# First version of a fused recommendation tower: hand-synchronised embedding gather, pairwise kernel products and a three-layer MLP over four batch tiles

A Trainium2 kernel in raw Bass, reviewed for correctness before it was run.

## The reference

~~~python
import numpy as np
import jax
import jax.numpy as jnp
def _softmax(x, axis=-1):
    return jax.nn.softmax(x, axis=axis)
def _gelu(x):
    return jax.nn.gelu(x, approximate=True)
def _silu(x):
    return jax.nn.silu(x)
def _sigmoid(x):
    return jax.nn.sigmoid(x)
def _layernorm(x, axis=-1, eps=1e-05):
    m = jnp.mean(x, axis=axis, keepdims=True)
    v = jnp.var(x, axis=axis, keepdims=True)
    return (x - m) / jnp.sqrt(v + eps)
def _scatter_add(tgt, idx, src, axis=0):
    return tgt.at[idx].add(src)
def _segment_sum(src, seg, n):
    return jax.ops.segment_sum(src, seg, n)
kernel_name = 'mk_dlrm_tower_d1_rec_r8_60fe41'
def setup_inputs(seed: int=0):
    np.random.seed(seed)
    _w = jnp.asarray
    def _rec_inputs():
        import jax
        import jax.numpy as jnp
        _tk = jax.random.key(seed)
        dense_ctx = jax.random.normal(jax.random.fold_in(_tk, 190), (512, 16), jnp.float32)
        ids = jnp.stack([jax.random.randint(jax.random.fold_in(_tk, 200 + f), (512,), 0, v, jnp.int32) for f, v in enumerate([12500, 12500, 12500, 125000, 1000, 12500, 1250, 1000, 1250, 1250, 12500, 1000, 1250, 125000, 125000, 1000, 1000, 12500, 12500, 1000, 12500, 1000, 1250, 1000, 1250, 1250, 1250, 1000, 1000, 1250, 1000, 1000])], axis=1)
        tbl_0 = 0.05 * jax.random.normal(jax.random.fold_in(_tk, 500 + 0), (12500, 64), jnp.float32)
        tbl_1 = 0.05 * jax.random.normal(jax.random.fold_in(_tk, 500 + 1), (12500, 64), jnp.float32)
        tbl_2 = 0.05 * jax.random.normal(jax.random.fold_in(_tk, 500 + 2), (12500, 64), jnp.float32)
        tbl_3 = 0.05 * jax.random.normal(jax.random.fold_in(_tk, 500 + 3), (125000, 64), jnp.float32)
        tbl_4 = 0.05 * jax.random.normal(jax.random.fold_in(_tk, 500 + 4), (1000, 64), jnp.float32)
        tbl_5 = 0.05 * jax.random.normal(jax.random.fold_in(_tk, 500 + 5), (12500, 64), jnp.float32)
        tbl_6 = 0.05 * jax.random.normal(jax.random.fold_in(_tk, 500 + 6), (1250, 64), jnp.float32)
        tbl_7 = 0.05 * jax.random.normal(jax.random.fold_in(_tk, 500 + 7), (1000, 64), jnp.float32)
        tbl_8 = 0.05 * jax.random.normal(jax.random.fold_in(_tk, 500 + 8), (1250, 64), jnp.float32)
        tbl_9 = 0.05 * jax.random.normal(jax.random.fold_in(_tk, 500 + 9), (1250, 64), jnp.float32)
        tbl_10 = 0.05 * jax.random.normal(jax.random.fold_in(_tk, 500 + 10), (12500, 64), jnp.float32)
        tbl_11 = 0.05 * jax.random.normal(jax.random.fold_in(_tk, 500 + 11), (1000, 64), jnp.float32)
        tbl_12 = 0.05 * jax.random.normal(jax.random.fold_in(_tk, 500 + 12), (1250, 64), jnp.float32)
        tbl_13 = 0.05 * jax.random.normal(jax.random.fold_in(_tk, 500 + 13), (125000, 64), jnp.float32)
        tbl_14 = 0.05 * jax.random.normal(jax.random.fold_in(_tk, 500 + 14), (125000, 64), jnp.float32)
        tbl_15 = 0.05 * jax.random.normal(jax.random.fold_in(_tk, 500 + 15), (1000, 64), jnp.float32)
        tbl_16 = 0.05 * jax.random.normal(jax.random.fold_in(_tk, 500 + 16), (1000, 64), jnp.float32)
        tbl_17 = 0.05 * jax.random.normal(jax.random.fold_in(_tk, 500 + 17), (12500, 64), jnp.float32)
        tbl_18 = 0.05 * jax.random.normal(jax.random.fold_in(_tk, 500 + 18), (12500, 64), jnp.float32)
        tbl_19 = 0.05 * jax.random.normal(jax.random.fold_in(_tk, 500 + 19), (1000, 64), jnp.float32)
        tbl_20 = 0.05 * jax.random.normal(jax.random.fold_in(_tk, 500 + 20), (12500, 64), jnp.float32)
        tbl_21 = 0.05 * jax.random.normal(jax.random.fold_in(_tk, 500 + 21), (1000, 64), jnp.float32)
        tbl_22 = 0.05 * jax.random.normal(jax.random.fold_in(_tk, 500 + 22), (1250, 64), jnp.float32)
        tbl_23 = 0.05 * jax.random.normal(jax.random.fold_in(_tk, 500 + 23), (1000, 64), jnp.float32)
        tbl_24 = 0.05 * jax.random.normal(jax.random.fold_in(_tk, 500 + 24), (1250, 64), jnp.float32)
        tbl_25 = 0.05 * jax.random.normal(jax.random.fold_in(_tk, 500 + 25), (1250, 64), jnp.float32)
        tbl_26 = 0.05 * jax.random.normal(jax.random.fold_in(_tk, 500 + 26), (1250, 64), jnp.float32)
        tbl_27 = 0.05 * jax.random.normal(jax.random.fold_in(_tk, 500 + 27), (1000, 64), jnp.float32)
        tbl_28 = 0.05 * jax.random.normal(jax.random.fold_in(_tk, 500 + 28), (1000, 64), jnp.float32)
        tbl_29 = 0.05 * jax.random.normal(jax.random.fold_in(_tk, 500 + 29), (1250, 64), jnp.float32)
        tbl_30 = 0.05 * jax.random.normal(jax.random.fold_in(_tk, 500 + 30), (1000, 64), jnp.float32)
        tbl_31 = 0.05 * jax.random.normal(jax.random.fold_in(_tk, 500 + 31), (1000, 64), jnp.float32)
        _rk = jax.random.fold_in(_tk, 7)
        W_top1 = 0.0606339 * jax.random.normal(jax.random.fold_in(_tk, 801), (272, 512), jnp.float32)
        W_top2 = 0.0441942 * jax.random.normal(jax.random.fold_in(_tk, 802), (512, 256), jnp.float32)
        W_top3 = 0.0625 * jax.random.normal(jax.random.fold_in(_tk, 803), (256, 1), jnp.float32)
        b_top1 = jnp.zeros((512,), jnp.float32)
        b_top2 = jnp.zeros((256,), jnp.float32)
        return (dense_ctx, ids, tbl_0, tbl_1, tbl_2, tbl_3, tbl_4, tbl_5, tbl_6, tbl_7, tbl_8, tbl_9, tbl_10, tbl_11, tbl_12, tbl_13, tbl_14, tbl_15, tbl_16, tbl_17, tbl_18, tbl_19, tbl_20, tbl_21, tbl_22, tbl_23, tbl_24, tbl_25, tbl_26, tbl_27, tbl_28, tbl_29, tbl_30, tbl_31, W_top1, b_top1, W_top2, b_top2, W_top3)
    dense_ctx, ids, tbl_0, tbl_1, tbl_2, tbl_3, tbl_4, tbl_5, tbl_6, tbl_7, tbl_8, tbl_9, tbl_10, tbl_11, tbl_12, tbl_13, tbl_14, tbl_15, tbl_16, tbl_17, tbl_18, tbl_19, tbl_20, tbl_21, tbl_22, tbl_23, tbl_24, tbl_25, tbl_26, tbl_27, tbl_28, tbl_29, tbl_30, tbl_31, W_top1, b_top1, W_top2, b_top2, W_top3 = _rec_inputs()
    def _L0_rec_setup():
        import jax, jax.numpy as jnp
        import numpy as np
        EMB_DIM = 64
        NUM_FIELDS = 32
        NUM_PAIRS = NUM_FIELDS * (NUM_FIELDS - 1) // 2
        D1 = 256
        BATCH = 256
        key = jax.random.key(seed)
        k1, k2, k3 = jax.random.split(key, 3)
        feat_emb = jax.random.normal(k1, (BATCH, NUM_FIELDS, EMB_DIM), dtype=jnp.float32)
        lim_k = float(np.sqrt(6.0 / (EMB_DIM + EMB_DIM)))
        kernel = jax.random.uniform(k2, (EMB_DIM, NUM_PAIRS, EMB_DIM), minval=-lim_k, maxval=lim_k, dtype=jnp.float32)
        lim_w = float(np.sqrt(6.0 / (NUM_PAIRS + D1)))
        W = jax.random.uniform(k3, (D1, NUM_PAIRS), minval=-lim_w, maxval=lim_w, dtype=jnp.float32)
        b = jnp.zeros((D1,), dtype=jnp.float32)
        return {'feat_emb': feat_emb, 'kernel': kernel, 'W': W, 'b': b}
    _L0_rec_all = _L0_rec_setup()
    _L0_rec_in = {k: v for k, v in _L0_rec_all.items() if k in ('kernel', 'W', 'b')}
    del _L0_rec_all
    return {'dense_ctx': dense_ctx, 'ids': ids, 'tbl_0': tbl_0, 'tbl_1': tbl_1, 'tbl_2': tbl_2, 'tbl_3': tbl_3, 'tbl_4': tbl_4, 'tbl_5': tbl_5, 'tbl_6': tbl_6, 'tbl_7': tbl_7, 'tbl_8': tbl_8, 'tbl_9': tbl_9, 'tbl_10': tbl_10, 'tbl_11': tbl_11, 'tbl_12': tbl_12, 'tbl_13': tbl_13, 'tbl_14': tbl_14, 'tbl_15': tbl_15, 'tbl_16': tbl_16, 'tbl_17': tbl_17, 'tbl_18': tbl_18, 'tbl_19': tbl_19, 'tbl_20': tbl_20, 'tbl_21': tbl_21, 'tbl_22': tbl_22, 'tbl_23': tbl_23, 'tbl_24': tbl_24, 'tbl_25': tbl_25, 'tbl_26': tbl_26, 'tbl_27': tbl_27, 'tbl_28': tbl_28, 'tbl_29': tbl_29, 'tbl_30': tbl_30, 'tbl_31': tbl_31, 'W_top1': W_top1, 'b_top1': b_top1, 'W_top2': W_top2, 'b_top2': b_top2, 'W_top3': W_top3, 'L0_rec_kernel': _L0_rec_in['kernel'], 'L0_rec_W': _L0_rec_in['W'], 'L0_rec_b': _L0_rec_in['b']}
def reference(dense_ctx, ids, tbl_0, tbl_1, tbl_2, tbl_3, tbl_4, tbl_5, tbl_6, tbl_7, tbl_8, tbl_9, tbl_10, tbl_11, tbl_12, tbl_13, tbl_14, tbl_15, tbl_16, tbl_17, tbl_18, tbl_19, tbl_20, tbl_21, tbl_22, tbl_23, tbl_24, tbl_25, tbl_26, tbl_27, tbl_28, tbl_29, tbl_30, tbl_31, W_top1, b_top1, W_top2, b_top2, W_top3, L0_rec_kernel, L0_rec_W, L0_rec_b):
    import jax
    import jax.numpy as jnp
    def _L0_rec_ref(feat_emb, kernel, W, b):
        import jax, jax.numpy as jnp
        import numpy as np
        EMB_DIM = 64
        NUM_FIELDS = 32
        NUM_PAIRS = NUM_FIELDS * (NUM_FIELDS - 1) // 2
        D1 = 256
        BATCH = 256
        num_fields = feat_emb.shape[1]
        rows, cols = np.triu_indices(num_fields, k=1)
        p = feat_emb[:, rows, :]
        q = feat_emb[:, cols, :]
        pij = jnp.einsum('bpe,dpe,bpd->bp', p, kernel, q)
        return pij @ W.T + b
    e = jnp.stack([tbl_0[ids[:, 0]], tbl_1[ids[:, 1]], tbl_2[ids[:, 2]], tbl_3[ids[:, 3]], tbl_4[ids[:, 4]], tbl_5[ids[:, 5]], tbl_6[ids[:, 6]], tbl_7[ids[:, 7]], tbl_8[ids[:, 8]], tbl_9[ids[:, 9]], tbl_10[ids[:, 10]], tbl_11[ids[:, 11]], tbl_12[ids[:, 12]], tbl_13[ids[:, 13]], tbl_14[ids[:, 14]], tbl_15[ids[:, 15]], tbl_16[ids[:, 16]], tbl_17[ids[:, 17]], tbl_18[ids[:, 18]], tbl_19[ids[:, 19]], tbl_20[ids[:, 20]], tbl_21[ids[:, 21]], tbl_22[ids[:, 22]], tbl_23[ids[:, 23]], tbl_24[ids[:, 24]], tbl_25[ids[:, 25]], tbl_26[ids[:, 26]], tbl_27[ids[:, 27]], tbl_28[ids[:, 28]], tbl_29[ids[:, 29]], tbl_30[ids[:, 30]], tbl_31[ids[:, 31]]], axis=1)
    z = _L0_rec_ref(e, L0_rec_kernel, L0_rec_W, L0_rec_b)
    z = z.reshape(z.shape[0], -1)
    h = jnp.concatenate([z, dense_ctx], axis=1)
    h = jnp.maximum(h @ W_top1 + b_top1, 0.0)
    h = jnp.maximum(h @ W_top2 + b_top2, 0.0)
    y = h @ W_top3
    return y
_drawn_inputs = setup_inputs
def setup_inputs(seed=0):
    import zlib
    import numpy as np
    out = dict(_drawn_inputs(seed))
    spreads = {'b_top1': (0.0, 0.1), 'b_top2': (0.0, 0.1), 'L0_rec_b': (0.0, 0.1)}
    factors = {'tbl_0': 3.303,
     'tbl_1': 3.068,
     'tbl_2': 3.264,
     'tbl_3': 3.445,
     'tbl_4': 3.634,
     'tbl_5': 3.196,
     'tbl_6': 3.033,
     'tbl_7': 3.08,
     'tbl_8': 3.29,
     'tbl_9': 2.954,
     'tbl_10': 3.424,
     'tbl_11': 3.242,
     'tbl_12': 3.258,
     'tbl_13': 3.309,
     'tbl_14': 3.125,
     'tbl_15': 3.443,
     'tbl_16': 3.553,
     'tbl_17': 3.222,
     'tbl_18': 3.258,
     'tbl_19': 2.949,
     'tbl_20': 3.085,
     'tbl_21': 3.588,
     'tbl_22': 3.633,
     'tbl_23': 3.117,
     'tbl_24': 3.357,
     'tbl_25': 3.181,
     'tbl_26': 3.339,
     'tbl_27': 3.3,
     'tbl_28': 3.416,
     'tbl_29': 3.548,
     'tbl_30': 3.248,
     'tbl_31': 3.337}
    for name, (base, spread) in spreads.items():
        noise = np.random.default_rng([zlib.crc32(name.encode()), seed]).standard_normal(out[name].shape)
        drawn = base * np.exp(spread * noise) if base else spread * noise
        out[name] = jnp.asarray(drawn.astype(out[name].dtype))
    for name, factor in factors.items():
        out[name] = (out[name] * factor).astype(out[name].dtype)
    return out
~~~

## The kernel

A first version; none has passed the check yet.

The kernel gathers 32 embeddings per row, forms the 496 outer-product pair scores with a resident kernel matrix, and runs the projection and MLP on 128-row tiles. Even and odd fields share the columns of `k_sb` in opposite partition halves, with zeroed halves in `emb_t` selecting the right one. TensorE makes the pair projections, VectorE multiplies them by the embeddings, and VectorE and ScalarE split the sums about four to one. Semaphores are pre-seeded with `SEED`, so waits that look one or two tiles back need no special case, and the tail of each even tile runs between units of the odd tile that follows.

~~~python
from contextlib import ExitStack
import concourse.bass as bass
from concourse import mybir
FIELDS, DIM = 32, 64
PAIRS = FIELDS * (FIELDS - 1) // 2
PAIR_SPLIT = 4
PBLOCK = PAIRS // PAIR_SPLIT
BATCH, ROWS = 512, 128
TILES = BATCH // ROWS
STEPS = TILES // 2
D1, CTX, H1, H2 = 256, 16, 512, 256
KCHUNK = 32 * DIM
def first_column(j):
    return (j // 2) * (j // 2 - 1) * DIM if j % 2 == 0 else (j // 2) ** 2 * DIM
KCOLS = first_column(FIELDS + 1)
KCHUNKS = KCOLS // KCHUNK
def cut_units():
    units = []
    for j in range(1, FIELDS):
        cuts = [(0, j)] if j <= 24 else [(0, (j + 1) // 2), ((j + 1) // 2, j - (j + 1) // 2)]
        units += [(j, i, n, max(1, round(n * 0.2))) for i, n in cuts]
    return units
UNITS_OF = cut_units()
UNITS = len(UNITS_OF)
SEED = 2 * UNITS
DVE_SUMS = UNITS - 1
PRODUCT_BUFFERS = 4
TAIL_STAGES = 5
TAIL_AFTER = (14, 18, 22, 26, 30)
def starts_pair(u):
    j, i0, *_ = UNITS_OF[u]
    return i0 == 0 and j == max(1, j // 2 * 2)
def last_unit(pair):
    return max(u for u, (j, *_) in enumerate(UNITS_OF) if j // 2 <= pair)
def build(nc, tables, ids, k_cols, w_pairs, b_pairs, ctx_t, w1, b1, w2, b2, w3, y):
    f32, i32 = mybir.dt.float32, mybir.dt.int32
    ALU, ACT, AX = mybir.AluOpType, mybir.ActivationFunctionType, mybir.AxisListType
    ctx = ExitStack()
    with ctx:
        def sb(name, shape, dt=f32):
            return ctx.enter_context(nc.sbuf_tensor(name, shape, dt))
        def sem(name):
            return ctx.enter_context(nc.semaphore(name))
        k_sb = sb("k_sb", [128, KCOLS])
        rows_id = [sb(f"rows_id{h}", [ROWS, FIELDS], i32) for h in range(2)]
        emb = [sb(f"emb{h}", [ROWS, FIELDS * DIM]) for h in range(2)]
        emb_t = [[sb(f"emb_t{s}{p}", [128, ROWS]) for p in range(2)] for s in range(2)]
        product = [sb(f"product{g}", [ROWS, 24, DIM]) for g in range(PRODUCT_BUFFERS)]
        pij = [sb(f"pij{h}", [ROWS, PAIRS]) for h in range(2)]
        pij_t = sb("pij_t", [PBLOCK, PAIR_SPLIT, ROWS])
        z_t = sb("z_t", [128, D1 // 128, ROWS])
        h1_t = sb("h1_t", [128, H1 // 128, ROWS])
        h2_t = sb("h2_t", [128, H2 // 128, ROWS])
        y_row = sb("y_row", [1, BATCH])
        ident = sb("ident", [128, 128])
        w_pairs_sb = sb("w_pairs_sb", [PBLOCK, PAIR_SPLIT, D1])
        b_pairs_sb = sb("b_pairs_sb", [128, D1 // 128])
        ctx_sb = [sb(f"ctx_sb{h}", [CTX, ROWS]) for h in range(2)]
        w1z_sb = sb("w1z_sb", [128, D1 // 128, H1])
        w1c_sb = sb("w1c_sb", [CTX, H1])
        b1_sb = sb("b1_sb", [128, H1 // 128])
        w2_sb = sb("w2_sb", [128, H1 // 128, H2])
        b2_sb = sb("b2_sb", [128, H2 // 128])
        w3_sb = sb("w3_sb", [128, H2 // 128])
        t_ps = [ctx.enter_context(nc.psum_tensor(f"t_ps{p}", [ROWS, 24, DIM], f32)) for p in range(2)]
        emb_ps = ctx.enter_context(nc.psum_tensor("emb_ps", [128, 512], f32))
        tail_ps = ctx.enter_context(nc.psum_tensor("tail_ps", [128, 512], f32))
        ids_loaded = [sem(f"ids_loaded{h}") for h in range(2)]
        ctx_loaded = [sem(f"ctx_loaded{h}") for h in range(2)]
        gathered = [[sem(f"gathered{h}_{m}") for m in range(FIELDS // 2)] for h in range(2)]
        k_loaded = [sem(f"k_loaded{c}") for c in range(KCHUNKS)]
        weights_loaded = sem("weights_loaded")
        zeroed = sem("zeroed")
        ident_ready = sem("ident_ready")
        emb_in_psum = sem("emb_in_psum")
        emb_t_ready = sem("emb_t_ready")
        t_ready = sem("t_ready")
        product_ready = sem("product_ready")
        act_summed = sem("act_summed")
        dve_summed = sem("dve_summed")
        tail_mm = sem("tail_mm")
        tail_out = sem("tail_out")
        y_stored = sem("y_stored")
        gathers_begun = sem("gathers_begun")
        context_free = sem("context_free")
        WEIGHTS = [(w_pairs_sb[:, :, :], w_pairs), (b_pairs_sb[:, :], b_pairs),
                   (w1z_sb[:, :, :], w1[0:D1, :].rearrange("(c p) o -> p c o", p=128)),
                   (w1c_sb[:, :], w1[D1:D1 + CTX, :]), (b1_sb[:, :], b1),
                   (w2_sb[:, :, :], w2.rearrange("(c p) o -> p c o", p=128)),
                   (b2_sb[:, :], b2), (w3_sb[:, :], w3)]
        block = ctx.enter_context(nc.Block())
        @block.sync
        def _(sp):
            with sp.Fori(0, STEPS) as step:
                for h in range(2):
                    first_row = sp.snap((step * 2 + h) * ROWS)
                    sp.wait_ge(product_ready, SEED + (step * 2 + h - 1) * UNITS)
                    sp.dma_start(rows_id[h][:, :], ids[bass.ds(first_row, ROWS), :])\
                      .then_inc(ids_loaded[h], 16)
                    sp.wait_ge(tail_mm, SEED + (step * 2 + h - 2) * TAIL_STAGES + 3)
                    sp.sem_inc(context_free, 1)
                    sp.dma_start(ctx_sb[h][:, :], ctx_t[:, bass.ds(first_row, ROWS)])\
                      .then_inc(ctx_loaded[h], 16)
            sp.wait_ge(tail_out, SEED + TILES * TAIL_STAGES)
            sp.dma_start(y, y_row[:, :]).then_inc(y_stored, 16)
            sp.wait_ge(y_stored, 16)
        @block.gpsimd
        def _(pool):
            pool.memset(ident[:, :], 0.0).then_inc(ident_ready, 1)
            pool.wait_ge(ident_ready, 1)
            pool.affine_select(out=ident[:, :], in_=ident[:, :], compare_op=ALU.not_equal, fill=1.0,
                               base=0, pattern=[[-1, 128]], channel_multiplier=1).then_inc(ident_ready, 1)
            with pool.Fori(0, STEPS) as step:
                for h in range(2):
                    pool.wait_ge(product_ready, SEED + (step * 2 + h - 1) * UNITS)
                    pool.wait_ge(ids_loaded[h], (step + 1) * 16)
                    pool.sem_inc(gathers_begun, 1)
                    for f in range(FIELDS):
                        pool.indirect_dma_start(
                            emb[h][:, f * DIM:(f + 1) * DIM], None, tables[f],
                            bass.IndirectOffsetOnAxis(rows_id[h][:, f:f + 1], 0),
                        ).then_inc(gathered[h][f // 2], 16)
        @block.tensor
        def _(pe):
            pe.wait_ge(ident_ready, 2)
            pe.wait_ge(zeroed, 4)
            def transpose_fields(step, h, m):
                pe.wait_ge(gathered[h][m], (step + 1) * 32)
                pe.wait_ge(emb_t_ready, SEED + (step * 2 + h) * (FIELDS // 2) + m)
                pe.transpose(emb_ps[:, 0:ROWS], emb[h][:, 2 * m * DIM:(2 * m + 2) * DIM],
                             ident[:, :]).then_inc(emb_in_psum, 1)
            def tail(step, h, stage):
                pe.wait_ge(tail_out, SEED + (step * 2 + h) * TAIL_STAGES + stage)
                if stage == 0:
                    pe.wait_ge(dve_summed, SEED + (step * 2 + h + 1) * DVE_SUMS)
                    pe.wait_ge(act_summed, SEED + (step * 2 + h + 1) * UNITS)
                    for c in range(PAIR_SPLIT):
                        done = pe.transpose(tail_ps[0:PBLOCK, c * ROWS:(c + 1) * ROWS],
                                            pij[h][:, c * PBLOCK:(c + 1) * PBLOCK], ident[:, :])
                if stage == 1:
                    pe.wait_ge(weights_loaded, 16 * len(WEIGHTS))
                    for o in range(D1 // 128):
                        for c in range(PAIR_SPLIT):
                            done = pe.matmul(tail_ps[:, o * ROWS:(o + 1) * ROWS],
                                             w_pairs_sb[:, c, o * 128:(o + 1) * 128], pij_t[:, c, :],
                                             start=c == 0, stop=c == PAIR_SPLIT - 1)
                if stage == 2:
                    pe.wait_ge(ctx_loaded[h], (step + 1) * 16)
                    for o in range(H1 // 128):
                        for c in range(D1 // 128):
                            pe.matmul(tail_ps[:, o * ROWS:(o + 1) * ROWS],
                                      w1z_sb[:, c, o * 128:(o + 1) * 128], z_t[:, c, :],
                                      start=c == 0, stop=False)
                        done = pe.matmul(tail_ps[:, o * ROWS:(o + 1) * ROWS],
                                         w1c_sb[:, o * 128:(o + 1) * 128], ctx_sb[h][:, :],
                                         start=False, stop=True)
                if stage == 3:
                    for o in range(H2 // 128):
                        for c in range(H1 // 128):
                            done = pe.matmul(tail_ps[:, o * ROWS:(o + 1) * ROWS],
                                             w2_sb[:, c, o * 128:(o + 1) * 128], h1_t[:, c, :],
                                             start=c == 0, stop=c == H1 // 128 - 1)
                if stage == 4:
                    for c in range(H2 // 128):
                        done = pe.matmul(tail_ps[0:1, 0:ROWS], w3_sb[:, c:c + 1], h2_t[:, c, :],
                                         start=c == 0, stop=c == H2 // 128 - 1)
                done.then_inc(tail_mm, 1)
            with pe.Fori(0, STEPS) as step:
                for h in range(2):
                    transpose_fields(step, h, 0)
                    for u, (j, i0, n, _) in enumerate(UNITS_OF):
                        if starts_pair(u):
                            if j // 2 + 1 < FIELDS // 2:
                                transpose_fields(step, h, j // 2 + 1)
                            pe.wait_ge(emb_t_ready, SEED + (step * 2 + h) * (FIELDS // 2) + j // 2 + 1)
                        at = first_column(j) + i0 * DIM
                        for c in range(at // KCHUNK, (at + n * DIM - 1) // KCHUNK + 1):
                            pe.wait_ge(k_loaded[c], 16)
                        pe.wait_ge(product_ready, SEED + (step * 2 + h) * UNITS + u - 1)
                        for a in range(0, n, 8):
                            w = min(8, n - a)
                            done = pe.matmul(t_ps[u % 2][:, a:a + w, :], emb_t[j // 2 % 2][j % 2][:, :],
                                             k_sb[:, at + a * DIM:at + (a + w) * DIM], start=True, stop=True)
                        done.then_inc(t_ready, 1)
                        if h == 1 and u in TAIL_AFTER:
                            tail(step, 0, TAIL_AFTER.index(u))
                for stage in range(TAIL_STAGES):
                    tail(step, 1, stage)
        @block.vector
        def _(dve):
            for s in range(2):
                for p in range(2):
                    dve.memset(emb_t[s][p][(1 - p) * DIM:(2 - p) * DIM, :], 0.0).then_inc(zeroed, 1)
            def sum_products(step, h, u):
                j, i0, n, by_act = UNITS_OF[u]
                if u == 0:
                    return
                dve.wait_ge(product_ready, SEED + (step * 2 + h) * UNITS + u + 1)
                q = j * (j - 1) // 2 + i0
                dve.tensor_reduce(pij[h][:, q:q + n - by_act],
                                  product[(h * UNITS + u) % PRODUCT_BUFFERS][:, 0:n - by_act, :], AX.X, ALU.add)\
                   .then_inc(dve_summed, 1)
            with dve.Fori(0, STEPS) as step:
                for h in range(2):
                    dve.wait_ge(tail_mm, SEED + (step * 2 + h - 2) * TAIL_STAGES + 1)
                    for u, (j, i0, n, _) in enumerate(UNITS_OF):
                        dve.wait_ge(t_ready, SEED + (step * 2 + h) * UNITS + u + 1)
                        dve.wait_ge(act_summed, SEED + (step * 2 + h) * UNITS + u + 1 - PRODUCT_BUFFERS)
                        before = u - PRODUCT_BUFFERS + (u < PRODUCT_BUFFERS)
                        dve.wait_ge(dve_summed, SEED + (step * 2 + h) * DVE_SUMS + before)
                        dve.tensor_tensor(
                            product[(h * UNITS + u) % PRODUCT_BUFFERS][:, 0:n, :], t_ps[u % 2][:, 0:n, :],
                            emb[h][:, i0 * DIM:(i0 + n) * DIM].rearrange("p (i e) -> p i e", e=DIM),
                            ALU.mult).then_inc(product_ready, 1)
                        if u > 0:
                            sum_products(step, h, u - 1)
                    sum_products(step, h, UNITS - 1)
        @block.scalar
        def _(act):
            for s in (product_ready, act_summed, dve_summed, t_ready, emb_t_ready, tail_mm, tail_out):
                act.nop().then_inc(s, SEED)
            for c in range(KCHUNKS):
                act.dma_start(k_sb[:, c * KCHUNK:(c + 1) * KCHUNK],
                              k_cols[:, c * KCHUNK:(c + 1) * KCHUNK]).then_inc(k_loaded[c], 16)
            for to, of in WEIGHTS:
                act.dma_start(to, of).then_inc(weights_loaded, 16)
            def copy_fields(step, h, m):
                tile = step * 2 + h
                act.wait_ge(emb_in_psum, tile * (FIELDS // 2) + m + 1)
                if m >= 2:
                    act.wait_ge(t_ready, SEED + tile * UNITS + last_unit(m - 2) + 1)
                else:
                    act.wait_ge(t_ready, SEED + (tile - 1) * UNITS + last_unit(m - 2 + FIELDS // 2) + 1)
                act.copy(emb_t[m % 2][0][0:DIM, :], emb_ps[0:DIM, 0:ROWS])
                act.copy(emb_t[m % 2][1][DIM:2 * DIM, :], emb_ps[DIM:2 * DIM, 0:ROWS])\
                   .then_inc(emb_t_ready, 1)
            def sum_products(step, h, u):
                j, i0, n, by_act = UNITS_OF[u]
                act.wait_ge(product_ready, SEED + (step * 2 + h) * UNITS + u + 1)
                q = j * (j - 1) // 2 + i0
                for i in range(n - by_act, n):
                    terms = product[(h * UNITS + u) % PRODUCT_BUFFERS][:, i, :]
                    done = act.activation(terms, terms, ACT.Copy,
                                          accum_out=pij[h][:, q + i:q + i + 1])
                done.then_inc(act_summed, 1)
            def tail(step, h, stage):
                act.wait_ge(tail_mm, SEED + (step * 2 + h) * TAIL_STAGES + stage + 1)
                if stage == 0:
                    done = act.copy(pij_t[:, :, :].rearrange("q c b -> q (c b)"), tail_ps[0:PBLOCK, :])
                if stage == 1:
                    act.wait_ge(weights_loaded, 16 * len(WEIGHTS))
                    for o in range(D1 // 128):
                        done = act.activation(z_t[:, o, :], tail_ps[:, o * ROWS:(o + 1) * ROWS],
                                              ACT.Identity, bias=b_pairs_sb[:, o:o + 1])
                if stage == 2:
                    for o in range(H1 // 128):
                        done = act.activation(h1_t[:, o, :], tail_ps[:, o * ROWS:(o + 1) * ROWS],
                                              ACT.Relu, bias=b1_sb[:, o:o + 1])
                if stage == 3:
                    for o in range(H2 // 128):
                        done = act.activation(h2_t[:, o, :], tail_ps[:, o * ROWS:(o + 1) * ROWS],
                                              ACT.Relu, bias=b2_sb[:, o:o + 1])
                if stage == 4:
                    done = act.copy(y_row[:, bass.ds((step * 2 + h) * ROWS, ROWS)], tail_ps[0:1, 0:ROWS])
                done.then_inc(tail_out, 1)
            with act.Fori(0, STEPS) as step:
                for h in range(2):
                    copy_fields(step, h, 0)
                    for u, (j, i0, n, _) in enumerate(UNITS_OF):
                        if starts_pair(u) and j // 2 + 1 < FIELDS // 2:
                            copy_fields(step, h, j // 2 + 1)
                        sum_products(step, h, u)
                        if h == 1 and u in TAIL_AFTER:
                            tail(step, 0, TAIL_AFTER.index(u))
                for stage in range(TAIL_STAGES):
                    tail(step, 1, stage)
def kernel(dense_ctx, ids, W_top1, b_top1, W_top2, b_top2, W_top3, L0_rec_kernel, L0_rec_W, L0_rec_b,
           **tbl):
    import numpy as np
    import concourse.bacc as bacc
    from concourse.bass_utils import run_bass_kernel_spmd
    def columns(v):
        return np.ascontiguousarray(np.asarray(v).reshape(-1, 128).T)
    i, j = np.triu_indices(FIELDS, k=1)
    number = {(int(a), int(b)): p for p, (a, b) in enumerate(zip(i, j))}
    order = [number[a, b] for b in range(FIELDS) for a in range(b)]
    kern = np.asarray(L0_rec_kernel)[:, order, :].reshape(DIM, PAIRS * DIM)
    k_cols = np.zeros((128, KCOLS), kern.dtype)
    for f in range(1, FIELDS):
        at, q, half = first_column(f), f * (f - 1) // 2 * DIM, f % 2 * DIM
        k_cols[half:half + DIM, at:at + f * DIM] = kern[:, q:q + f * DIM]
    w_pairs = np.asarray(L0_rec_W)[:, order].T.reshape(PAIR_SPLIT, PBLOCK, D1).transpose(1, 0, 2)
    arrays = {f"tbl_{f}": np.asarray(tbl[f"tbl_{f}"]) for f in range(FIELDS)}
    arrays |= {
        "ids": np.asarray(ids), "k_cols": k_cols, "w_pairs": np.ascontiguousarray(w_pairs),
        "b_pairs": columns(L0_rec_b), "ctx_t": np.ascontiguousarray(np.asarray(dense_ctx).T),
        "w1": np.asarray(W_top1), "b1": columns(b_top1), "w2": np.asarray(W_top2),
        "b2": columns(b_top2), "w3": columns(W_top3),
    }
    nc = bacc.Bacc("TRN2", target_bir_lowering=False, num_devices=1)
    given = {name: nc.dram_tensor(name, a.shape, mybir.dt.from_np(a.dtype), kind="ExternalInput").ap()
             for name, a in arrays.items()}
    y = nc.dram_tensor("y", (1, BATCH), mybir.dt.float32, kind="ExternalOutput").ap()
    tables = [given.pop(f"tbl_{f}") for f in range(FIELDS)]
    build(nc, tables, *given.values(), y)
    got = run_bass_kernel_spmd(nc, [arrays], core_ids=[0])
    return got.results[0]["y"].reshape(BATCH, 1)
~~~

## The check

The check is the build for the chip, then a run in the instruction-level simulator with its race detector on. The run must end, and the outputs must be finite and agree with the reference within bounds. The ways it can end:

A. it passes
B. a data race: two accesses to the same memory (SBUF, PSUM or DRAM) that nothing orders, a PSUM bank conflict among them
C. a semaphore race: a wait that different increments can meet, or an increment or clear that is not ordered with a wait and can change what the wait sees
D. deadlock or hang: instructions wait on each other for ever, whether the build finds the cycle, the simulator stops, or the run times out
E. NaN or inf turns up in an output or on the way
F. wrong values: finite, but they differ from the reference by more than the check allows
G. a read of memory that was never written or still holds another tile's data, or an access out of bounds
H. the build refuses the kernel: no space, an operand or instruction that the hardware rules do not allow, or a check of the builder such as low-precision accumulation
I. the chip stops the program with an error

## The review, before the run

**Constants.** There are 24 + 7·2 = 38 units, so `DVE_SUMS` is 37 and `SEED` is 76. `KCOLS` is 16384, in 8 chunks. SBUF use is about 140 KB per partition. PSUM is 3 + 3 + 1 + 1 = 8 banks, exactly full. Each 8-block matmul fills one bank.

**Seeds.** The lowest seeded wait is 76 − 38 = 38, so no threshold is negative. PE cannot increment `t_ready` before `emb_t_ready` reaches 77, and that needs an ACT copy issued after all the seeding `nop`s. Every DVE increment of a seeded semaphore follows `t_ready`, so no foreign increment overtakes a seed. `emb_in_psum` is unseeded and its wait carries no `SEED`. The highest seeded count is 228.

**`t_ps`.** PE waits for `product_ready` at `u - 1`, which means unit u−2 was consumed. 38 is even, so the parity holds across tiles. DVE reads three banks while PE writes the other three.

**`product`.** The index `(h * UNITS + u) % PRODUCT_BUFFERS` stays continuous because 76 is a multiple of 4.
- The ACT wait is global unit − 3, so unit g−4 is done.
- For the DVE count, u=0 gives −3 (unit 34 of the previous tile), u=3 gives 0 (its unit 37) and u=4 gives 0 (unit 0 has no DVE sum). All are exact.
- The in-place ACT columns and the columns DVE reduces are disjoint.
- DVE's own read-after-write is covered by its wait on `product_ready`.

**`emb_t` and `emb_ps`.** A copy for m waits until the last unit of pair m−2 has been multiplied, or the matching pair of the previous tile. PE's next transpose waits for the preceding copy. Only the second of the two copies increments; that is enough because ScalarE is strict FIFO. The zero halves are written once, PE waits for `zeroed` 4, and ACT never touches them.

**`emb` and `rows_id`.** The reload for tile t waits for `SEED + (t-1)*38`, so every product of tile t−2 is done, and behind it every transpose and gather. DVE has no `gathered` wait, but unit j reads fields below j. PE had already waited for those pairs before it signalled `t_ready`. The two gathers on one semaphore are only awaited at their full sum, 32 then 64.

**Tail.** PE stage s waits for all earlier `tail_out`, and ACT waits for the matching `tail_mm`. Accumulation groups run one after another in the bank, so a later start clears no open group.
- `pij[h]` is rewritten only after stage 0 of tile t−2. ACT inherits that order through `product_ready`.
- `ctx_sb` waits for stage 2 of tile t−2, which is `+ 3`.
- `weights_loaded` is awaited at 128, the full total.

**Deadlock.** Stage 0 of the even tile needs only sums of the finished tile. At u=14, ACT sums unit 14 and then waits for `tail_mm`, which PE issues after matmul 14. PE at u=18 needs only ACT's work after u=14. SP's order of ids then context blocks nothing: tile 2 context waits for 79, reached at u=22 of tile 1.

**Layout and numerics.** Even fields end at block 240 and odd fields at 256, and the host zero-fills the rest, so zero times NaN cannot occur. `order` sorts pairs by (j, i) for both kernel and W, matching `q = j*(j-1)//2 + i0`. The 124-row blocks match the transposes. Biases and `w3` are laid out by `columns`. All arithmetic is fp32.

**Least trust.** The builder forms cannot be closed from the text alone:
- `nop().then_inc(s, SEED)` adds 76, while the Trainium skill's front page states compute increments as 1.
- A matmul writes a 3-D `t_ps` slice from a 2-D `k_sb` slice with equal element counts.
- `tensor_reduce` takes axis and op by position.
- `accum_out` must overwrite its destination rather than add to it.

After those comes reliance on a last instruction's increment covering earlier ones on the same engine. The Trainium skill's PSUM page supports this: matmuls complete in program order and the ScalarE queue is FIFO.

Chances: A 66%, B 8%, C 5%, D 3%, E 1%, F 4%, G 2%, H 10%, I 1%.

Forecast: A.

## The result

The version passed the check.

## Why

The run ended, its values agreed with the reference, and the race detector reported nothing. No earlier try and no run with a part left out is shown. The mechanisms below come from counting in the code, and every slip named is not run.

**Seeds.** `act.nop().then_inc(s, SEED)` adds 76 before ACT reaches its first copy. PE's first product needs `emb_t_ready` at 77, so it needs that copy. No DVE or PE increment of a seeded semaphore can therefore arrive before its seed. A seed below 38 would have made the SP and Pool wait at `SEED + (0 - 1) * UNITS` negative.

**Product ring.** The slot is `product[(h * UNITS + u) % PRODUCT_BUFFERS]`. Two tiles make 76 units, a multiple of 4, so the ring also closes over the loop. With plain `u % PRODUCT_BUFFERS` it would break, because 38 % 4 is 2. Unit 0 of an odd tile would then land on unit 36's slot, while the `act_summed` and `dve_summed` waits count only the sums up to unit 34, and no other wait shows DVE's own sum of unit 36 complete.

**DVE sum count.** Unit 0 has no DVE sum, so a tile has 37. The term `before = u - PRODUCT_BUFFERS + (u < PRODUCT_BUFFERS)` corrects for this. At u = 0 it gives −3, which means 34 sums of the previous tile, ending with unit 34. Without the correction, −4 would stop at unit 33, although DVE's own `product_ready` waits in `sum_products` would still cover its read of the slot.

**PSUM.** PE waits for `SEED + (step * 2 + h) * UNITS + u - 1` before it rewrites `t_ps[u % 2]`, so unit u − 2 has been read. Each half fills three whole banks, so the two engines are never in one of these banks at the same time. In `tail_ps`, PE waits for every earlier `tail_out`, and each accumulation group ends before the next one starts in that bank.

**Gathers.** DVE reads `emb[h]` with no `gathered` wait of its own. The units of field j read fields below j. PE has passed `pe.wait_ge(gathered[h][m], (step + 1) * 32)` for those pairs before it raises `t_ready`. The reload waits until all products of tile t − 2 are done, so the first trip's 32 has been reached before the second trip adds to it.

**Scores.** DVE's wait at `SEED + (step * 2 + h - 2) * TAIL_STAGES + 1` guards the reuse of `pij[h]`. ACT is covered twice: it inherits the order through `product_ready`, and its own `tail` stage 0 of tile t − 2, earlier in its program, waits for the same `tail_mm` count. Moving the DVE wait below the first `tensor_tensor` would therefore still leave ACT covered.

**Values.** Even and odd fields share columns of `k_sb` in opposite partition halves, and the memsets of `emb_t` zero the half that is not wanted. `k_cols` starts from `np.zeros`, so the unused even-half blocks 240 to 255 are finite.

The pass also answers the builder questions within this check. The seed increment of 76, the 3-D matmul output and the positional reduce arguments were accepted. `pij` is never initialised, so an `accum_out` that added to its destination would have met unwritten memory.

The evidence does not settle the error margin, what `gathers_begun` and `context_free` are for (nothing waits on them), or which waits are redundant.

## On a chip

The Trainium skill's front page gives compute semaphores an increment of 1, so whether a chip applies the `nop` increment of 76 as the simulator does is left open (not run). That `accum_out` overwrites its destination on a chip rests only on the code and this simulator pass. Nothing shown covers chip timing or 64 gathers queued on the Pool queue.

## The review in hindsight

The forecast was right. The deciding step was to put real numbers into the waits where the index wraps: "u=0 gives −3 (unit 34 of the previous tile), u=3 gives 0 (its unit 37) and u=4 gives 0 (unit 0 has no DVE sum)". Together with the ACT count and "76 is a multiple of 4", this closed one possible data race, the product ring across tiles and loop trips.

The second sound step was to follow order through a third engine. The review found no `gathered` wait on DVE and named the PE wait through which DVE inherits its order, instead of calling it a race. For ACT's writes to `pij[h]` it named the path through `product_ready`, which holds, but did not mention that ACT's own `tail` stage 0 of tile t − 2 already waits for the same `tail_mm` count.

The 10% on a build refusal was reasonable. The four builder forms it listed could not be decided by reading, and the run decided them. The `accum_out` doubt could have been sharpened: `pij` is never cleared, so an adding accumulator would have read unwritten memory on the first tile, which is case G or E rather than a refusal. This does not change the forecast.

## What to carry to other kernels

When a hand-synchronised kernel seeds its semaphores so that one formula serves every trip, evaluate each wait at the first trip, at each wrap of a buffer ring, and wherever one unit skips its increment. Check that no other increment can arrive before the seed. Where an engine reads a buffer with no wait on its writer, find the earlier wait, in its own program or on another engine, through which the order is inherited, and check that it covers all the slices read. When several DMAs in flight together share one semaphore, accept only a wait for the full sum, and check that the next trip cannot start adding before that sum has been reached.
